# A change to a kernel

A Trainium2 kernel in raw Bass for eight cores. Each change is traced through the code before it is run; then its result is given, and at the end why.

## The inputs

From the reference program:

~~~python
kernel_name = 'mk_seq_postln_d1_jaxref_2048_a02b2d'
def setup_inputs(seed: int = 0):
    np.random.seed(seed)
    _w = jnp.asarray
    def _L0_attn_setup():
        import jax, jax.numpy as jnp
        import numpy as np
        B, S, D, H = (4, 2048, 2048, 16)
        DH = D // H
        key = jax.random.key(seed)
        ks = jax.random.split(key, 11)
        p = 0.02
        return {'x': jax.random.normal(ks[0], (B, S, D), jnp.float32), 'Wq': jax.random.normal(ks[1], (D, D), jnp.float32) * p, 'bq': jax.random.normal(ks[2], (D,), jnp.float32) * p, 'Wk': jax.random.normal(ks[3], (D, D), jnp.float32) * p, 'bk': jax.random.normal(ks[4], (D,), jnp.float32) * p, 'Wv': jax.random.normal(ks[5], (D, D), jnp.float32) * p, 'bv': jax.random.normal(ks[6], (D,), jnp.float32) * p, 'Wo': jax.random.normal(ks[7], (D, D), jnp.float32) * p, 'bo': jax.random.normal(ks[8], (D,), jnp.float32) * p, 'spiral_weight': jax.random.normal(ks[9], (H,), jnp.float32), 'helix_rotation': jax.random.normal(ks[10], (D,), jnp.float32)}
    _L0_attn_in = _L0_attn_setup()
    def _L0_ffn_setup():
        import jax, jax.numpy as jnp
        import numpy as np
        L, N, E, H, K = (2048, 8, 2048, 8192, 8)
        key = jax.random.key(seed)
        ks = jax.random.split(key, 6)
        return {'x': jax.random.normal(ks[0], (L, N, E), dtype=jnp.float32), 'proj1': jax.random.normal(ks[1], (H, E), dtype=jnp.float32) * 0.02, 'proj1_bias': jax.random.normal(ks[2], (H,), dtype=jnp.float32) * 0.02, 'proj2': jax.random.normal(ks[3], (E, H), dtype=jnp.float32) * 0.02, 'proj2_bias': jax.random.normal(ks[4], (E,), dtype=jnp.float32) * 0.02, 'gate_w': jax.random.normal(ks[5], (E, K), dtype=jnp.float32)}
    _L0_ffn_in = _L0_ffn_setup()
    _d = {
        "L0_attn_x": _L0_attn_in["x"],
        "L0_attn_Wq": _L0_attn_in["Wq"],
        "L0_attn_bq": _L0_attn_in["bq"],
        "L0_attn_Wk": _L0_attn_in["Wk"],
        "L0_attn_bk": _L0_attn_in["bk"],
        "L0_attn_Wv": _L0_attn_in["Wv"],
        "L0_attn_bv": _L0_attn_in["bv"],
        "L0_attn_Wo": _L0_attn_in["Wo"],
        "L0_attn_bo": _L0_attn_in["bo"],
        "L0_attn_spiral_weight": _L0_attn_in["spiral_weight"],
        "L0_attn_helix_rotation": _L0_attn_in["helix_rotation"],
        "L0_ffn_proj1": _L0_ffn_in["proj1"],
        "L0_ffn_proj1_bias": _L0_ffn_in["proj1_bias"],
        "L0_ffn_proj2": _L0_ffn_in["proj2"],
        "L0_ffn_proj2_bias": _L0_ffn_in["proj2_bias"],
        "L0_ffn_gate_w": _L0_ffn_in["gate_w"],
    }
    _x0 = _d["L0_attn_x"]
    _d["L0_attn_x"] = jax.random.normal(jax.random.fold_in(jax.random.key(seed), 1), (4, 2048, 2048), dtype=_x0.dtype)
    del _x0
    return _d
~~~

## The kernel

This version passes the check below. Parts that the changes do not touch are left out, as marked.

~~~python
import contextlib
import math
import numpy as np
import ml_dtypes
import concourse.bass as bass
import concourse.mybir as mybir
from concourse.bass_utils import run_bass_kernel_spmd
F32 = mybir.dt.float32
BF16 = mybir.dt.bfloat16
AF = mybir.ActivationFunctionType
ALU = mybir.AluOpType
AX = mybir.AxisListType
BF = ml_dtypes.bfloat16
PI = math.pi
RSQRT_DH = 1.0 / math.sqrt(128.0)
EPS = 1e-5
NRING = 6
G_P2 = 64
def ring(n):
    return n % NRING
def ring_full(n):
    return 16 * (n // NRING + 1)
def jobs(h):
    return 10 if h < 13 else 6 if h < 15 else 0
def per_step(h):
    return 10 if h < 13 else 8
def norm_step(h):
    return 12 if h < 13 else 13
def turn(h, tc):
    return 18 * h - (h > 0) + tc + (h > 0 and tc > 2) + (h < 15 and tc > norm_step(h))
WO_DONE = [(1, 2, 3, 4)] * 2 + [(3, 4, 1, 2)] + [(1, 2, 3, 4)] * 5
TR_BANK = [4, 6, 0, 4, 0, 4, 0, 4]
def build():
    nc = bass.Bass("TRN2", target_bir_lowering=False)
    xtc = nc.dram_tensor("xtc", [16, 128, 2048], F32, kind="ExternalInput").ap()
    xn = nc.dram_tensor("xn", [1024, 2048], F32, kind="ExternalInput").ap()
    wqt = nc.dram_tensor("wqt", [16, 128, 2048], F32, kind="ExternalInput").ap()
    wkt = nc.dram_tensor("wkt", [16, 128, 2048], F32, kind="ExternalInput").ap()
    wvc = nc.dram_tensor("wvc", [16, 128, 2048], F32, kind="ExternalInput").ap()
    won = nc.dram_tensor("won", [16, 128, 2048], F32, kind="ExternalInput").ap()
    p1t = nc.dram_tensor("p1t", [64, 128, 2048], F32, kind="ExternalInput").ap()
    p2n = nc.dram_tensor("p2n", [4, 16, 128, 2048], F32, kind="ExternalInput").ap()
    bvr = nc.dram_tensor("bvr", [1, 2048], F32, kind="ExternalInput").ap()
    bor = nc.dram_tensor("bor", [1, 2048], F32, kind="ExternalInput").ap()
    b2r = nc.dram_tensor("b2r", [1, 2048], F32, kind="ExternalInput").ap()
    b1b = nc.dram_tensor("b1b", [128, 64], F32, kind="ExternalInput").ap()
    consts = nc.dram_tensor("consts", [128, 72], F32, kind="ExternalInput").ap()
    ident = nc.dram_tensor("ident", [128, 128], BF16, kind="ExternalInput").ap()
    x1_scr = nc.dram_tensor("x1_scr", [1024, 2048], F32, kind="Internal").ap()
    r2_scr = nc.dram_tensor("r2_scr", [1024, 512], F32, kind="Internal").ap()
    out = nc.dram_tensor("out", [1024, 2048], F32, kind="ExternalOutput").ap()
    with contextlib.ExitStack() as ctx:
        def sbuf(name, shape, dt, **kw):
            return ctx.enter_context(nc.sbuf_tensor(name, shape, dt, **kw))
        def sem(name):
            return ctx.enter_context(nc.semaphore(name))
        H = sbuf("H", [128, 65536], BF16, is_transpose_dest=True)
        X = sbuf("X", [128, 16384], BF16)
        W = sbuf("W", [128, NRING * 2048], BF16)
        wslab = [W[:, i * 2048:(i + 1) * 2048] for i in range(NRING)]
        b2_bc = sbuf("b2_bc", [128, 2048], F32)
        bo_bc = sbuf("bo_bc", [128, 2048], F32)
        ident_sb = sbuf("ident_sb", [128, 128], BF16)
        ln_st = [sbuf(f"ln_st{i}", [128, 24], F32) for i in range(8)]
        ln_mv = [sbuf(f"ln_mv{i}", [128, 2], F32) for i in range(8)]
        ln_sd = [sbuf(f"ln_sd{i}", [128, 1], F32) for i in range(8)]
        ln_rs = [sbuf(f"ln_rs{i}", [128, 1], F32) for i in range(8)]
        ln_nm = [sbuf(f"ln_nm{i}", [128, 1], F32) for i in range(8)]
        eps_sb = sbuf("eps_sb", [128, 1], F32)
        pool_a = [H[:, 49152 + i * 1024:49152 + (i + 1) * 1024] for i in range(16)]
# ... lines 71 to 74 left out
        rec = X[:, 11264:13312].bitcast(F32)
        avraw = X[:, 13312:15360].bitcast(F32)
        sq_q = X[:, 15360:16384]
# ... lines 78 to 81 left out
        xb = [H[:, 16384 + i * 4096:20480 + i * 4096].bitcast(F32) for i in range(3)]
# ... lines 83 to 104 left out
        b1_sb = sbuf("b1_sb", [128, 64], F32)
        ones_sq_sb = sbuf("ones_sq_sb", [128, 128], BF16)
        onesf_sb = sbuf("onesf_sb", [128, 128], F32)
        nmax = sbuf("nmax", [128, 2], F32)
# ... lines 109 to 115 left out
        ps = ctx.enter_context(nc.psum_tensor("ps", [128, 4096], F32))
        bank = [ps[:, i * 512:(i + 1) * 512] for i in range(8)]
        pair = [ps[:, 0:1024], ps[:, 1024:2048]]
        ps_av = ps[:, 2048:3072]
        s_bias, s_late = sem("s_bias"), sem("s_late")
        s_bo = sem("s_bo")
        s_bv = [sem("s_bv0"), sem("s_bv1")]
        s_b2 = sem("s_b2")
        s_x = [sem(f"s_x{i}") for i in range(16)]
        s_wk, s_wq = sem("s_wk"), sem("s_wq")
        s_wv = [sem(f"s_wv{i}") for i in range(4)]
        s_w = [sem(f"s_w{i}") for i in range(NRING)]
        s_wo = [sem(f"s_wo{i}") for i in range(16)]
        s_wl = [sem(f"s_wl{i}") for i in range(4)]
        s_xb = [sem(f"s_xb{i}") for i in range(3)]
# ... lines 131 to 135 left out
        pe_k, pe_q, pe_v = sem("pe_k"), sem("pe_q"), sem("pe_v")
        pe_nsum, pe_nall = sem("pe_nsum"), sem("pe_nall")
        pe_sc, pe_av, pe_den = sem("pe_sc"), sem("pe_av"), sem("pe_den")
        pe_wo, pe_tr = sem("pe_wo"), sem("pe_tr")
        pe_f1, pe_p2, pe_f2 = sem("pe_f1"), sem("pe_p2"), sem("pe_f2")
        a_trig, a_k, a_q = sem("a_trig"), sem("a_k"), sem("a_q")
        a_ksq, a_qsq, a_exp = sem("a_ksq"), sem("a_qsq"), sem("a_exp")
        a_av, a_den = sem("a_av"), sem("a_den")
        a_sd1, a_x1 = sem("a_sd1"), sem("a_x1")
        a_xt, a_gelu, a_sd2 = sem("a_xt"), sem("a_gelu"), sem("a_sd2")
        a_out = sem("a_out")
        d_trig, d_const, d_v = sem("d_trig"), sem("d_const"), sem("d_v")
        d_nsel, d_nprod = sem("d_nsel"), sem("d_nprod")
        d_acc, d_hl, d_norm = sem("d_acc"), sem("d_hl"), sem("d_norm")
        d_r1 = sem("d_r1")
# ... lines 151 to 155 left out
        def x_t(c, i):
            return H[:, c * 8192 + i * 512:c * 8192 + (i + 1) * 512]
        def v_blk(c, b):
            o = 32768 + (c % 2) * 8192 + b * 512
            return H[:, o:o + 512]
        def half(i, n=1024):
            return slice(i * n, (i + 1) * n)
        block = ctx.enter_context(nc.Block())
        @block.sync
        def _(e):
            e.dma_start(out=consts_sb[:], in_=consts[:]).then_inc(s_bias, 16)
            for c in range(4):
                if c == 1:
                    e.wait_ge(d_v, 8)
                    e.dma_start(out=b1_sb[:], in_=b1b[:]).then_inc(s_late, 16)
                    e.dma_start(out=ident_sb[:], in_=ident[:]).then_inc(s_late, 16)
                    e.dma_start(out=bo_bc[:], in_=bor.to_broadcast([128, 2048]),
                                ).then_inc(s_bo, 16)
                if c >= 2:
                    e.wait_ge(d_v, 16 * (c - 1))
# ... lines 176 to 178 left out
            e.wait_ge(pe_v, 64)
            e.wait_ge(pe_q, 32)
            e.wait_ge(pe_sc, 248)
            for s in range(3):
                e.dma_start(out=xb[s], in_=xn[s * 128:(s + 1) * 128, :]).then_inc(s_xb[s], 16)
            e.wait_ge(d_v, 64)
            e.wait_ge(pe_den, 16)
            e.dma_start(out=b2_bc[:], in_=b2r.to_broadcast([128, 2048])).then_inc(s_b2, 16)
            for s in range(8):
                e.wait_ge(a_x1, s + 1)
                e.dma_start(out=x1_scr[s * 128:(s + 1) * 128, :],
                            in_=xb[s % 3]).then_inc(s_x1w[s % 3], 16)
                if s + 3 < 8:
                    e.wait_ge(s_x1w[s % 3], 16 * (s // 3 + 1))
                    e.dma_start(out=xb[s % 3],
                                in_=xn[(s + 3) * 128:(s + 4) * 128, :],
                                ).then_inc(s_xb[s % 3], 16)
            e.wait_ge(s_x1w[0], 48)
            e.wait_ge(s_x1w[1], 48)
            e.wait_ge(s_x1w[2], 32)
            def x1_load(n):
                p, s = divmod(n, 8)
                e.dma_start(out=x1ld[n % 4],
                            in_=x1_scr[s * 128:(s + 1) * 128, half(p, 512)],
                            ).then_inc(s_x1r[n % 4], 16)
# ... lines 204 to 231 left out
        def _(e):
            def load(dst, src, done):
                e.dma_start(out=dst, in_=src, max_dma_last_dim=8192).then_inc(done, 16)
            load(wslab[0], wkt[0], s_wk)
            for g in range(4):
                load(H[:, half(g, 2048)], xtc[g], s_x[g])
# ... lines 238 to 271 left out
            def slab(n, src):
                load(wslab[ring(n)], src, s_w[ring(n)])
# ... lines 274 to 296 left out
        def _(t):
            def k_mm(c, i, b):
                return t.matmul(bank[b], wslab[0][:, half(i, 128)], x_t(c, i),
                                start=(i == 0), stop=(i == 15))
            def q_mm(c, i, b):
                return t.matmul(bank[b], wslab[1][:, half(i, 128)], x_t(c, i),
                                start=(i == 0), stop=(i == 15))
            def v_mm(blk, i, b):
                return t.matmul(bank[b], x_t(blk // 4, i)[:, half(blk % 4, 128)],
                                wslab[2 + i // 4][:, half(i % 4, 512)],
                                start=(i == 0), stop=(i == 15))
            def norm_sums(h, dst):
                t.wait_ge(a_ksq, 2 * (h + 1))
                t.wait_ge(a_qsq, h + 1)
                for c in range(4):
                    t.matmul(dst[32 * c:32 * c + 32, 0:512], ones_sq_sb[:, 0:32],
                             hl[:, half(c, 512)], start=True, stop=True)
                for c in range(2):
                    ins = t.matmul(dst[64 * c:64 * c + 64, 512:1024],
                                   ones_sq_sb[:, 0:64], sq_q[:, half(c, 512)],
                                   start=True, stop=True)
                ins.then_inc(pe_nsum, 1)
            def norm_all(h, dst):
                t.wait_ge(d_nsel, h + 1)
                t.matmul(dst[:, 0:8], onesf_sb[:], nsel[:], start=True,
                         stop=True).then_inc(pe_nall, 1)
            for g in range(4):
                t.wait_ge(s_x[g], 16)
                if g == 0:
                    t.wait_ge(s_wk, 16)
# ... lines 327 to 340 left out
            for g in range(4):
# ... lines 342 to 350 left out
                for b, to in ((4, 0), (5, 2), (6, 3), (7, 1)):
# ... lines 352 to 360 left out
                    if g == 3:
                        ins.then_inc(pe_v, 1)
            def k_job(c, b):
                for i in range(16):
                    if i % 4 == 0:
                        t.wait_ge(s_x[4 * c + i // 4], 16)
                    ins = k_mm(c, i, b)
                ins.then_inc(pe_k, 1)
            def v_job(blk, b):
                for i in range(16):
                    ins = v_mm(blk, i, b)
                ins.then_inc(pe_v, 1)
            t.wait_ge(d_v, 3)
            k_job(2, 4)
            t.wait_ge(d_v, 4)
            v_job(8, 5)
            t.wait_ge(a_k, 3)
            v_job(9, 4)
            t.wait_ge(d_v, 9)
            k_job(3, 5)
            t.wait_ge(d_v, 10)
            v_job(10, 4)
            t.wait_ge(d_v, 7)
            norm_sums(0, pair[1])
            t.wait_ge(a_k, 4)
            v_job(11, 5)
            norm_all(0, pair[1])
            t.wait_ge(s_late, 32)
            def filler(h, u):
                j, i = divmod(u, 16)
                b = 6 + j % 2
                if i == 0:
                    if j < 2:
                        if h == 0:
                            t.wait_ge((a_k, a_q)[j], 2)
                        elif h <= 13:
                            t.wait_ge(d_v, 4 * h + 11 + j)
                        else:
                            t.wait_ge(a_q, 2 * h + 1 + j)
                    elif j < 6:
                        t.wait_ge(a_k, 4 * (h + 1) + j - 1)
                    elif j < 8:
                        t.wait_ge(a_q, 2 * (h + 1) + j - 5)
                    else:
                        t.wait_ge(d_v, 4 * h + j + 5)
                if u == 0:
                    t.wait_ge(s_wk, 16 * (h + 2))
                if u == 64:
                    t.wait_ge(s_wq, 16 * (h + 2))
                if j == 6 and h % 4 == 1 and i % 4 == 0:
                    t.wait_ge(s_wv[i // 4], 16 * (h // 4 + 2))
                if j < 4:
                    ins = k_mm(j, i, b)
                elif j < 6:
                    ins = q_mm(j - 4, i, b)
                else:
                    ins = v_mm((12 + 4 * h + j - 6) % 16, i, b)
                if i == 15:
                    ins.then_inc(pe_k if j < 4 else pe_q if j < 6 else pe_v, 1)
            def fill(h, u0, u1):
                for u in range(u0, min(u1, 16 * jobs(h))):
                    filler(h, u)
            def p_v(n):
                h, tc = divmod(n, 16)
                t.wait_ge(a_exp, n + 1)
                if tc == 0 and h > 0:
                    t.wait_ge(a_av, h)
                if h % 4 == 0 and tc in (0, 12, 13, 14, 15):
                    t.wait_ge(d_v, 4 * h + max(12, tc + 1))
                for sc in range(2):
                    ins = t.matmul(bank[4 + sc], v_blk(h // 4, tc)[:, half(h % 4, 128)],
                                   pbuf[n % 3][:, half(sc, 512)],
                                   start=(tc == 0), stop=(tc == 15))
                ins.then_inc(pe_av, 1)
            def denom(h, dst):
                t.wait_ge(d_hl, h + 1)
                for sc in range(2):
                    for part in range(2):
                        ins = t.matmul(dst[:, half(sc, 512)], ones_sq_sb[:],
                                       hl[:, half(2 * part + sc, 512)],
                                       start=(part == 0), stop=(part == 1))
                ins.then_inc(pe_den, 1)
            def wo_ready(d):
                t.wait_ge(s_wo[d], 16)
                t.wait_ge(d_norm, d + 1)
            def wo_mm(s, d, c):
                ins = t.matmul(bank[s * 4 + c], pool_a[d][:, half(s, 128)],
                               wo_sb[d][:, half(c, 512)], start=(d == 0), stop=(d == 15))
                if d == 15:
                    ins.then_inc(pe_wo, 1)
            for h in range(16):
                t.wait_ge(a_k, 4 * (h + 1))
                t.wait_ge(a_q, 2 * (h + 1))
                for tc in range(16):
# ... lines 455 to 476 left out
                    if tc == 2 and h > 0:
                        t.wait_ge(a_exp, n)
                        denom(h - 1, pair[(k + 1) % 2])
                    if tc == norm_step(h) and h < 15:
                        t.wait_ge(a_exp, n)
                        norm_sums(h + 1, pair[(k + 1) % 2])
                    if tc == norm_step(h) + 1 and h < 15:
# ... lines 484 to 486 left out
                    if h == 15 and tc >= 2:
# ... lines 488 to 492 left out
                    if n > 0:
                        p_v(n - 1)
                    fill(h, u + per_step(h) // 2, u + per_step(h))
            p_v(255)
            def transposes(s, b0):
                t.wait_ge(d_x1bf, s + 1)
                for k in range(2):
                    dst = bank[b0 + k].bitcast(BF16)
                    for i in range(8):
                        c = (k * 8 + i) * 128
                        ins = t.transpose(dst[:, i * 128:(i + 1) * 128],
                                          x1bf[s % 2][:, c:c + 128], ident_sb[:])
                    ins.then_inc(pe_tr, 1)
            t.wait_ge(a_av, 16)
            for d in range(8):
                for c in (0, 1):
                    wo_mm(1, d, c)
            t.wait_ge(a_exp, 255)
            denom(15, pair[(turn(15, 15) + 1) % 2])
            for d in range(8, 14):
                for c in (0, 1):
                    wo_mm(1, d, c)
            t.wait_ge(a_exp, 256)
            t.wait_ge(a_den, 16)
            for d in range(14):
                for c in range(4):
# ... lines 519 to 524 left out
            for s in range(2, 8):
                for c in ((2, 3, 0, 1) if s == 2 else range(4)):
                    b = (s % 2) * 4 + c
                    t.wait_ge(d_r1, 4 * (s - 2) + c + 1)
                    if s == 2 and c == 1:
                        t.wait_ge(d_r1, 6)
                        transposes(0, 4)
                    if s == 3 and c % 2 == 0:
                        t.wait_ge(a_xt, 2 + c)
                    if s > 3 and c == 0:
                        t.wait_ge(a_xt, 2 * (s - 1))
                    for d in range(16):
                        ins = t.matmul(bank[b], pool_a[d][:, half(s, 128)],
                                       wo_sb[d][:, half(c, 512)],
                                       start=(d == 0), stop=(d == 15))
                    ins.then_inc(pe_wo, 1)
                    if s == 2 and c == 1:
                        t.wait_ge(d_r1, 8)
                        transposes(1, 6)
                    if s > 2 and c == 1:
                        transposes(s - 1, TR_BANK[s - 1])
            def f1(ho, c, b):
                for i in range(16):
                    ins = t.matmul(bank[b], wslab[ring(ho)][:, half(i, 128)],
                                   X[:, i * 1024 + c * 512:i * 1024 + (c + 1) * 512],
                                   start=(i == 0), stop=(i == 15))
                return ins
            t.wait_ge(s_w[0], ring_full(0))
            t.wait_ge(a_xt, 14)
            f1(0, 0, 0)
            t.wait_ge(s_w[1], ring_full(1))
            f1(1, 0, 2)
            t.wait_ge(d_r1, 32)
            transposes(7, TR_BANK[7])
            t.wait_ge(a_xt, 16)
            f1(0, 1, 1).then_inc(pe_f1, 1)
            f1(1, 1, 3).then_inc(pe_f1, 1)
            for ho in range(2, 64):
                b0 = 2 * (ho % 4)
                t.wait_ge(s_w[ring(ho)], ring_full(ho))
                if ho >= 4:
                    t.wait_ge(a_gelu, ho - 3)
                for i in range(16):
                    for c in range(2):
                        ins = t.matmul(bank[b0 + c], wslab[ring(ho)][:, half(i, 128)],
                                       X[:, i * 1024 + c * 512:i * 1024 + (c + 1) * 512],
                                       start=(i == 0), stop=(i == 15))
                ins.then_inc(pe_f1, 1)
            for p in range(4):
                groups = ([[2 * i, 2 * i + 1] for i in range(8)] if p < 3 else
# ... lines 575 to 601 left out
        def _(a):
# ... lines 603 to 608 left out
            def k_out(h, c):
                a.wait_ge(pe_k, 4 * h + c + 1)
                a.activation(out=kbuf[h % 2][:, half(c, 512)], in_=k_from(h, c),
                             func=AF.Identity, scale=sinv[:, h:h + 1],
                             bias=bks[:, h:h + 1]).then_inc(a_k, 1)
            def q_out(h, c):
                a.wait_ge(pe_q, 2 * h + c + 1)
                a.activation(out=qbuf[h % 2][:, half(c, 512)], in_=q_from(h, c),
                             func=AF.Identity, scale=qsc[:, h:h + 1],
                             bias=bqs[:, h:h + 1]).then_inc(a_q, 1)
            def k_from(h, c):
                return bank[(0, 6, 4, 5)[c]] if h == 0 else bank[6 + c % 2]
            def q_from(h, c):
                return bank[(1, 7)[c]] if h == 0 else bank[6 + c % 2]
            def k_square(h, i):
                a.wait_ge(a_k, 4 * h + 2 * i + 2)
                a.activation(out=hl[:, half(i)], in_=kbuf[h % 2][:, half(i)],
                             func=AF.Square).then_inc(a_ksq, 1)
            def q_square(h):
                a.wait_ge(a_q, 2 * h + 2)
                a.activation(out=sq_q, in_=qbuf[h % 2],
                             func=AF.Square).then_inc(a_qsq, 1)
            def p_v_out(h):
                a.wait_ge(pe_av, 16 * (h + 1))
                if h > 0:
                    a.wait_ge(d_norm, h)
                a.activation(out=avraw, in_=ps_av, func=AF.Copy).then_inc(a_av, 1)
            def denom_out(h, src):
                a.wait_ge(pe_den, h + 1)
                a.activation(out=rec, in_=src, func=AF.Copy).then_inc(a_den, 1)
# ... lines 639 to 676 left out
            denom_out(15, pair[(turn(15, 15) + 1) % 2])
            def xt_copy(s):
                for k in range(2):
                    a.wait_ge(pe_tr, 2 * s + k + 1)
                    a.activation(
                        out=X[:, k * 8192:(k + 1) * 8192].rearrange(
                            "p (i c) -> p i c", c=1024)[:, :, half(s, 128)],
                        in_=bank[TR_BANK[s] + k].bitcast(BF16).rearrange(
                            "p (i c) -> p i c", c=128),
                        func=AF.Copy).then_inc(a_xt, 1)
            for s in range(8):
                if s > 2:
# ... lines 689 to 693 left out
                if s == 7:
                    xt_copy(7)
                a.activation(out=xb[s % 3], in_=xb[s % 3], func=AF.Identity,
                             scale=ln_rs[s][:], bias=ln_nm[s][:]).then_inc(a_x1, 1)
                if s == 1:
                    xt_copy(0)
                    xt_copy(1)
            a.wait_ge(s_late, 32)
            for ho in range(64):
                a.wait_ge(pe_f1, ho + 1)
                if ho == 16:
                    a.wait_ge(s_x1w[0], 48)
                    a.wait_ge(s_x1w[1], 48)
                    a.wait_ge(s_x1w[2], 32)
                a.activation(out=hid[ho], in_=ps[:, half(ho % 4)], func=AF.Gelu,
                             bias=b1_sb[:, ho:ho + 1]).then_inc(a_gelu, 1)
            for s in range(8):
                a.wait_ge(d_mv2, s + 1)
# ... lines 712 to 718 left out
        def _(v):
# ... lines 720 to 746 left out
            def v_out(m, b):
                c = m // 16
                v.wait_ge(pe_v, m + 1)
                if m % 16 == 0:
                    v.wait_ge(s_bv[c % 2], 16 * (c // 2 + 1))
                    if c >= 2:
                        v.wait_ge(pe_av, 64 * (c - 1))
                v.tensor_add(v_blk(c, m % 16), bank[b], bv_bc[c % 2]).then_inc(d_v, 1)
            def norm_pick(h, src):
                v.wait_ge(pe_nsum, h + 1)
                v.tensor_reduce(nmax[:], src.rearrange("p (n f) -> p n f", n=2), AX.X,
                                ALU.max)
                v.drain()
                v.tensor_scalar(nsel[:, 0:4], pick8_sb[:, 0:4], nmax[:, 0:1], None, ALU.mult)
                v.tensor_scalar(nsel[:, 4:8], pick8_sb[:, 4:8], nmax[:, 1:2], None,
                                ALU.mult).then_inc(d_nsel, 1)
            def norm_out(h, src):
                v.wait_ge(pe_nall, h + 1)
                v.tensor_reduce(nbc[:], src[:, 0:8].rearrange("p (n f) -> p n f", n=2),
                                AX.X, ALU.max)
                v.drain()
                if h > 0:
                    v.wait_ge(g_root, h)
                v.tensor_scalar(nprod[:], nbc[:, 0:1], nbc[:, 1:2], 1e-30, ALU.mult,
                                ALU.add).then_inc(d_nprod, 1)
            def recip(h, i):
                v.wait_ge(a_den, h + 1)
                v.reciprocal(rec[:, half(i, 256)], rec[:, half(i, 256)])
            def normalise(h):
                v.wait_ge(a_av, h + 1)
                v.drain()
                v.tensor_mul(pool_a[h], avraw, rec).then_inc(d_norm, 1)
            for m in range(11):
                v_out(m, ((2, 3, 4, 5), (0, 2, 3, 1), (5, 4, 4))[m // 4][m % 4])
            norm_pick(0, pair[1])
            v_out(11, 5)
            norm_out(0, pair[1])
            for h in range(16):
                for tc in range(16):
# ... lines 786 to 790 left out
                    if tc == 1:
                        v.wait_ge(a_exp, n + 1)
                        v.drain()
                        v.tensor_add(acc, pbuf[(n - 1) % 3], pbuf[n % 3]).then_inc(d_acc, 2)
                    if tc > 1:
                        v.wait_ge(a_exp, n + 1)
                        v.drain()
                        v.tensor_add(acc, acc, pbuf[n % 3]).then_inc(d_acc, 1)
                    if h > 0 and 3 <= tc <= 6:
                        recip(h - 1, tc - 3)
                    if h > 0 and tc == 7:
                        normalise(h - 1)
                    for j in range(6, jobs(h)):
# ... lines 804 to 810 left out
            for i in range(4):
                recip(15, i)
            normalise(15)
            def add_bo(s, c):
                if c == 0:
                    v.wait_ge(s_xb[s % 3], 16 * (s // 3 + 1))
                v.tensor_add(xb[s % 3][:, half(c, 512)], xb[s % 3][:, half(c, 512)],
                             bo_bc[:, half(c, 512)])
            v.wait_ge(s_bo, 16)
            for s in range(3):
                for c in range(4):
                    add_bo(s, c)
            v.drain()
            for s in range(8):
                for c in range(4):
                    v.wait_ge(pe_wo, 4 * s + WO_DONE[s][c])
                    v.tensor_add(xb[s % 3][:, half(c, 512)], bank[(s % 2) * 4 + c],
                                 xb[s % 3][:, half(c, 512)]).then_inc(d_r1, 1)
                    v.drain()
                    v.bn_stats(ln_st[s][:, c * 6:(c + 1) * 6], xb[s % 3][:, half(c, 512)])
                    if c == 2 and 2 <= s < 7:
                        add_bo(s + 1, 0)
                        add_bo(s + 1, 1)
# ... lines 834 to 845 left out
                if 2 <= s < 7:
                    add_bo(s + 1, 2)
                    add_bo(s + 1, 3)
                    v.drain()
            v.wait_ge(s_b2, 16)
            def add_b2(n):
                v.wait_ge(s_x1r[n % 4], 16 * (n // 4 + 1))
                v.tensor_add(x1ld[n % 4], x1ld[n % 4], b2_bc[:, half(n // 8, 512)])
# ... lines 854 to 885 left out
def stage_inputs(L0_attn_x, L0_attn_Wq, L0_attn_bq, L0_attn_Wk, L0_attn_bk,
# ... lines 887 to 892 left out
    def slabs(W, oc, ec):
        A = np.asarray(W, f).T
        return np.ascontiguousarray(
            A.reshape(ec, 128, oc, 128).transpose(2, 1, 0, 3)
        ).reshape(oc, 128, ec * 128)
    def chunks(A):
        return np.ascontiguousarray(
            A.reshape(4, 4, 128, 4, 512).transpose(3, 0, 2, 1, 4)
        ).reshape(16, 128, 2048)
# ... lines 902 to 905 left out
    def by_head(a):
        return np.asarray(a, f).reshape(16, 128).T
    consts = np.concatenate(
        [by_head(L0_attn_helix_rotation), by_head(L0_attn_bq), by_head(L0_attn_bk),
         np.tile(np.asarray(L0_attn_spiral_weight, f), (128, 1)), pick8], axis=1)
# ... lines 911 to 930 left out
        b, half = divmod(c, 2)
# ... lines 932 to 939 left out
def kernel(**inputs):
    in_maps = stage_inputs(**inputs)
    nc = build()
    res = run_bass_kernel_spmd(nc, in_maps, core_ids=list(range(8)))
    out = np.empty((4, 2048, 2048), np.float32)
    for c in range(8):
        b, half = divmod(c, 2)
        out[b, half * 1024:(half + 1) * 1024, :] = res.results[c]["out"]
    return out
~~~

## The check

Each version is built for the chip and then run in the instruction-level simulator with its race detector on. The run must end, and the outputs must be finite and agree with the reference within bounds. A version can fail by a data race, a semaphore race, a deadlock, NaN or inf, wrong values, a read of memory that it has not written, or a refusal by the build. The simulator fills memory that was never written with NaN and refuses most reads of bytes that still belong to an earlier tile.

## Change 1, to the kernel above

~~~diff
--- before.py
+++ after.py
@@ -28,8 +28,7 @@
     return 12 if h < 13 else 13
 def turn(h, tc):
     return 18 * h - (h > 0) + tc + (h > 0 and tc > 2) + (h < 15 and tc > norm_step(h))
-WO_DONE = [(1, 2, 3, 4)] * 2 + [(3, 4, 1, 2)] + [(1, 2, 3, 4)] * 5
-TR_BANK = [4, 6, 0, 4, 0, 4, 0, 4]
+TR_BANKS = [(6, 7), (0, 1), (2, 3), (6, 7), (2, 3), (6, 7), (2, 3), (1, 3)]
 def build():
     nc = bass.Bass("TRN2", target_bir_lowering=False)
     xtc = nc.dram_tensor("xtc", [16, 128, 2048], F32, kind="ExternalInput").ap()
@@ -46,6 +45,7 @@
     b1b = nc.dram_tensor("b1b", [128, 64], F32, kind="ExternalInput").ap()
     consts = nc.dram_tensor("consts", [128, 72], F32, kind="ExternalInput").ap()
     ident = nc.dram_tensor("ident", [128, 128], BF16, kind="ExternalInput").ap()
+    xbo_scr = nc.dram_tensor("xbo_scr", [1024, 2048], F32, kind="Internal").ap()
     x1_scr = nc.dram_tensor("x1_scr", [1024, 2048], F32, kind="Internal").ap()
     r2_scr = nc.dram_tensor("r2_scr", [1024, 512], F32, kind="Internal").ap()
     out = nc.dram_tensor("out", [1024, 2048], F32, kind="ExternalOutput").ap()
@@ -63,9 +63,9 @@
         ident_sb = sbuf("ident_sb", [128, 128], BF16)
         ln_st = [sbuf(f"ln_st{i}", [128, 24], F32) for i in range(8)]
         ln_mv = [sbuf(f"ln_mv{i}", [128, 2], F32) for i in range(8)]
-        ln_sd = [sbuf(f"ln_sd{i}", [128, 1], F32) for i in range(8)]
-        ln_rs = [sbuf(f"ln_rs{i}", [128, 1], F32) for i in range(8)]
-        ln_nm = [sbuf(f"ln_nm{i}", [128, 1], F32) for i in range(8)]
+        ln_cols = sbuf("ln_cols", [128, 24], F32)
+        ln_sd, ln_rs, ln_nm = [[ln_cols[:, k * 8 + i:k * 8 + i + 1] for i in range(8)]
+                               for k in range(3)]
         eps_sb = sbuf("eps_sb", [128, 1], F32)
         pool_a = [H[:, 49152 + i * 1024:49152 + (i + 1) * 1024] for i in range(16)]
         kbuf = [X[:, i * 2048:(i + 1) * 2048] for i in range(2)]
@@ -74,6 +74,8 @@
         acc = X[:, 9216:11264].bitcast(F32)
         rec = X[:, 11264:13312].bitcast(F32)
         avraw = X[:, 13312:15360].bitcast(F32)
+        rec15 = H[:, 28672:30720].bitcast(F32)
+        avraw15 = H[:, 30720:32768].bitcast(F32)
         sq_q = X[:, 15360:16384]
         hl = b2_bc[:, 0:1024].bitcast(BF16)
         bv_bc = [b2_bc[:, 1024 + i * 512:1536 + i * 512] for i in range(2)]
@@ -105,6 +107,7 @@
         b1_sb = sbuf("b1_sb", [128, 64], F32)
         ones_sq_sb = sbuf("ones_sq_sb", [128, 128], BF16)
         onesf_sb = sbuf("onesf_sb", [128, 128], F32)
+        xpiece = [sbuf(f"xpiece{i}", [128, 512], F32) for i in range(2)]
         nmax = sbuf("nmax", [128, 2], F32)
         nsel = sbuf("nsel", [128, 8], F32)
         nbc = sbuf("nbc", [128, 2], F32)
@@ -122,6 +125,9 @@
         s_bv = [sem("s_bv0"), sem("s_bv1")]
         s_b2 = sem("s_b2")
         s_x = [sem(f"s_x{i}") for i in range(16)]
+        s_xp = [sem("s_xp0"), sem("s_xp1")]
+        s_xbo = [sem("s_xbo0"), sem("s_xbo1")]
+        s_wk0 = [sem(f"s_wk0_{i}") for i in range(4)]
         s_wk, s_wq = sem("s_wk"), sem("s_wq")
         s_wv = [sem(f"s_wv{i}") for i in range(4)]
         s_w = [sem(f"s_w{i}") for i in range(NRING)]
@@ -147,7 +153,7 @@
         d_trig, d_const, d_v = sem("d_trig"), sem("d_const"), sem("d_v")
         d_nsel, d_nprod = sem("d_nsel"), sem("d_nprod")
         d_acc, d_hl, d_norm = sem("d_acc"), sem("d_hl"), sem("d_norm")
-        d_r1 = sem("d_r1")
+        d_xbo, d_r1 = sem("d_xbo"), sem("d_r1")
         d_mv1, d_x1bf = sem("d_mv1"), sem("d_x1bf")
         d_r2, d_mv2, d_nm2 = sem("d_r2"), sem("d_mv2"), sem("d_nm2")
         d_out = sem("d_out")
@@ -164,23 +170,43 @@
         @block.sync
         def _(e):
             e.dma_start(out=consts_sb[:], in_=consts[:]).then_inc(s_bias, 16)
-            for c in range(4):
-                if c == 1:
-                    e.wait_ge(d_v, 8)
-                    e.dma_start(out=b1_sb[:], in_=b1b[:]).then_inc(s_late, 16)
-                    e.dma_start(out=ident_sb[:], in_=ident[:]).then_inc(s_late, 16)
-                    e.dma_start(out=bo_bc[:], in_=bor.to_broadcast([128, 2048]),
-                                ).then_inc(s_bo, 16)
-                if c >= 2:
-                    e.wait_ge(d_v, 16 * (c - 1))
+            def load_bv(c):
                 e.dma_start(out=bv_bc[c % 2],
                             in_=bvr[:, half(c, 512)].to_broadcast([128, 512]),
                             ).then_inc(s_bv[c % 2], 16)
+            e.wait_ge(s_x[1], 16)
+            load_bv(0)
+            e.wait_ge(d_v, 12)
+            load_bv(1)
+            e.dma_start(out=b1_sb[:], in_=b1b[:]).then_inc(s_late, 16)
+            e.dma_start(out=ident_sb[:], in_=ident[:]).then_inc(s_late, 16)
+            e.dma_start(out=bo_bc[:], in_=bor.to_broadcast([128, 2048]),
+                        ).then_inc(s_bo, 16)
+            for i in range(33):
+                if i == 8:
+                    e.wait_ge(d_v, 16)
+                    load_bv(2)
+                if i == 20:
+                    e.wait_ge(d_v, 32)
+                    load_bv(3)
+                if i < 32:
+                    if i >= 2:
+                        e.wait_ge(s_xbo[i % 2], 16 * (i // 2))
+                    e.dma_start(out=xpiece[i % 2][:],
+                                in_=xn[half(i // 4, 128), half(i % 4, 512)],
+                                ).then_inc(s_xp[i % 2], 16)
+                if i > 0:
+                    e.wait_ge(d_xbo, i)
+                    e.dma_start(out=xbo_scr[half((i - 1) // 4, 128), half((i - 1) % 4, 512)],
+                                in_=xpiece[(i - 1) % 2][:]).then_inc(s_xbo[(i - 1) % 2], 16)
+            e.wait_ge(s_xbo[0], 256)
+            e.wait_ge(s_xbo[1], 256)
             e.wait_ge(pe_v, 64)
             e.wait_ge(pe_q, 32)
             e.wait_ge(pe_sc, 248)
             for s in range(3):
-                e.dma_start(out=xb[s], in_=xn[s * 128:(s + 1) * 128, :]).then_inc(s_xb[s], 16)
+                e.dma_start(out=xb[s],
+                            in_=xbo_scr[s * 128:(s + 1) * 128, :]).then_inc(s_xb[s], 16)
             e.wait_ge(d_v, 64)
             e.wait_ge(pe_den, 16)
             e.dma_start(out=b2_bc[:], in_=b2r.to_broadcast([128, 2048])).then_inc(s_b2, 16)
@@ -191,7 +217,7 @@
                 if s + 3 < 8:
                     e.wait_ge(s_x1w[s % 3], 16 * (s // 3 + 1))
                     e.dma_start(out=xb[s % 3],
-                                in_=xn[(s + 3) * 128:(s + 4) * 128, :],
+                                in_=xbo_scr[(s + 3) * 128:(s + 4) * 128, :],
                                 ).then_inc(s_xb[s % 3], 16)
             e.wait_ge(s_x1w[0], 48)
             e.wait_ge(s_x1w[1], 48)
@@ -232,8 +258,8 @@
         def _(e):
             def load(dst, src, done):
                 e.dma_start(out=dst, in_=src, max_dma_last_dim=8192).then_inc(done, 16)
-            load(wslab[0], wkt[0], s_wk)
             for g in range(4):
+                load(wslab[0][:, half(g, 512)], wkt[0][:, half(g, 512)], s_wk0[g])
                 load(H[:, half(g, 2048)], xtc[g], s_x[g])
                 load(wslab[2 + g], wvc[g], s_wv[g])
             load(wslab[1], wqt[0], s_wq)
@@ -321,9 +347,8 @@
                 t.matmul(dst[:, 0:8], onesf_sb[:], nsel[:], start=True,
                          stop=True).then_inc(pe_nall, 1)
             for g in range(4):
+                t.wait_ge(s_wk0[g], 16)
                 t.wait_ge(s_x[g], 16)
-                if g == 0:
-                    t.wait_ge(s_wk, 16)
                 for i in range(4 * g, 4 * g + 4):
                     ins = k_mm(0, i, 0)
                 if g == 3:
@@ -366,10 +391,11 @@
                         t.wait_ge(s_x[4 * c + i // 4], 16)
                     ins = k_mm(c, i, b)
                 ins.then_inc(pe_k, 1)
-            def v_job(blk, b):
-                for i in range(16):
+            def v_job(blk, b, i0=0, i1=16):
+                for i in range(i0, i1):
                     ins = v_mm(blk, i, b)
-                ins.then_inc(pe_v, 1)
+                if i1 == 16:
+                    ins.then_inc(pe_v, 1)
             t.wait_ge(d_v, 3)
             k_job(2, 4)
             t.wait_ge(d_v, 4)
@@ -377,15 +403,13 @@
             t.wait_ge(a_k, 3)
             v_job(9, 4)
             t.wait_ge(d_v, 9)
-            k_job(3, 5)
+            v_job(10, 5)
             t.wait_ge(d_v, 10)
-            v_job(10, 4)
-            t.wait_ge(d_v, 7)
+            k_job(3, 4)
+            t.wait_ge(d_v, 11)
+            v_job(11, 5, 0, 11)
             norm_sums(0, pair[1])
-            t.wait_ge(a_k, 4)
-            v_job(11, 5)
-            norm_all(0, pair[1])
-            t.wait_ge(s_late, 32)
+            v_job(11, 5, 11, 16)
             def filler(h, u):
                 j, i = divmod(u, 16)
                 b = 6 + j % 2
@@ -404,7 +428,7 @@
                     else:
                         t.wait_ge(d_v, 4 * h + j + 5)
                 if u == 0:
-                    t.wait_ge(s_wk, 16 * (h + 2))
+                    t.wait_ge(s_wk, 16 * (h + 1))
                 if u == 64:
                     t.wait_ge(s_wq, 16 * (h + 2))
                 if j == 6 and h % 4 == 1 and i % 4 == 0:
@@ -484,86 +508,103 @@
                         norm_all(h + 1, pair[(k + 1) % 2])
                     u = per_step(h) * tc
                     fill(h, u, u + per_step(h) // 2)
+                    if n == 0:
+                        norm_all(0, pair[1])
                     if h == 15 and tc >= 2:
                         if tc == 2:
                             t.wait_ge(a_q, 32)
                         wo_ready(tc - 2)
                         for c in (2, 3):
                             wo_mm(1, tc - 2, c)
+                    if n == 255:
+                        t.wait_ge(a_exp, 255)
+                        for d in range(3):
+                            for c in (0, 1):
+                                wo_mm(0, d, c)
                     if n > 0:
                         p_v(n - 1)
                     fill(h, u + per_step(h) // 2, u + per_step(h))
+            for d in range(3, 8):
+                for c in (0, 1):
+                    wo_mm(0, d, c)
             p_v(255)
-            def transposes(s, b0):
+            def transposes(s):
                 t.wait_ge(d_x1bf, s + 1)
                 for k in range(2):
-                    dst = bank[b0 + k].bitcast(BF16)
+                    dst = bank[TR_BANKS[s][k]].bitcast(BF16)
                     for i in range(8):
                         c = (k * 8 + i) * 128
                         ins = t.transpose(dst[:, i * 128:(i + 1) * 128],
                                           x1bf[s % 2][:, c:c + 128], ident_sb[:])
                     ins.then_inc(pe_tr, 1)
+            for d in range(8, 14):
+                for c in (0, 1):
+                    wo_mm(0, d, c)
             t.wait_ge(a_av, 16)
-            for d in range(8):
+            for d in range(14):
                 for c in (0, 1):
                     wo_mm(1, d, c)
-            t.wait_ge(a_exp, 255)
-            denom(15, pair[(turn(15, 15) + 1) % 2])
-            for d in range(8, 14):
-                for c in (0, 1):
-                    wo_mm(1, d, c)
-            t.wait_ge(a_exp, 256)
+                if d == 5:
+                    t.wait_ge(a_exp, 256)
+                    denom(15, pair[1])
             t.wait_ge(a_den, 16)
             for d in range(14):
-                for c in range(4):
+                for c in (2, 3):
                     wo_mm(0, d, c)
             for d in range(14, 16):
                 wo_ready(d)
                 for s in range(2):
                     for c in range(4):
                         wo_mm(s, d, c)
+            t.wait_ge(s_late, 32)
             for s in range(2, 8):
-                for c in ((2, 3, 0, 1) if s == 2 else range(4)):
-                    b = (s % 2) * 4 + c
+                for c in range(4):
                     t.wait_ge(d_r1, 4 * (s - 2) + c + 1)
-                    if s == 2 and c == 1:
-                        t.wait_ge(d_r1, 6)
-                        transposes(0, 4)
-                    if s == 3 and c % 2 == 0:
-                        t.wait_ge(a_xt, 2 + c)
-                    if s > 3 and c == 0:
+                    if s == 3 and c == 2:
+                        t.wait_ge(a_xt, 2)
+                    if s == 4 and c == 0:
+                        t.wait_ge(a_xt, 4)
+                    if s >= 4 and c == 2:
                         t.wait_ge(a_xt, 2 * (s - 1))
                     for d in range(16):
-                        ins = t.matmul(bank[b], pool_a[d][:, half(s, 128)],
+                        ins = t.matmul(bank[(s % 2) * 4 + c], pool_a[d][:, half(s, 128)],
                                        wo_sb[d][:, half(c, 512)],
                                        start=(d == 0), stop=(d == 15))
                     ins.then_inc(pe_wo, 1)
-                    if s == 2 and c == 1:
+                    if s == 2 and c == 3:
                         t.wait_ge(d_r1, 8)
-                        transposes(1, 6)
-                    if s > 2 and c == 1:
-                        transposes(s - 1, TR_BANK[s - 1])
+                        transposes(0)
+                    if s == 3 and c == 1:
+                        t.wait_ge(d_r1, 10)
+                        transposes(1)
+                    if s == 3 and c == 3:
+                        transposes(2)
+                    if s >= 4 and c == 2:
+                        transposes(s - 1)
             def f1(ho, c, b):
                 for i in range(16):
                     ins = t.matmul(bank[b], wslab[ring(ho)][:, half(i, 128)],
                                    X[:, i * 1024 + c * 512:i * 1024 + (c + 1) * 512],
                                    start=(i == 0), stop=(i == 15))
                 return ins
-            t.wait_ge(s_w[0], ring_full(0))
-            t.wait_ge(a_xt, 14)
-            f1(0, 0, 0)
-            t.wait_ge(s_w[1], ring_full(1))
-            f1(1, 0, 2)
-            t.wait_ge(d_r1, 32)
-            transposes(7, TR_BANK[7])
+            for ho in range(4):
+                t.wait_ge(s_w[ho], ring_full(ho))
+                if ho == 0:
+                    t.wait_ge(a_xt, 8)
+                if ho == 1:
+                    t.wait_ge(a_xt, 14)
+                if ho == 2:
+                    t.wait_ge(d_r1, 29)
+                if ho == 3:
+                    transposes(7)
+                f1(ho, 0, 2 * ho)
             t.wait_ge(a_xt, 16)
-            f1(0, 1, 1).then_inc(pe_f1, 1)
-            f1(1, 1, 3).then_inc(pe_f1, 1)
-            for ho in range(2, 64):
+            for ho in range(4):
+                f1(ho, 1, 2 * ho + 1).then_inc(pe_f1, 1)
+            for ho in range(4, 64):
                 b0 = 2 * (ho % 4)
                 t.wait_ge(s_w[ring(ho)], ring_full(ho))
-                if ho >= 4:
-                    t.wait_ge(a_gelu, ho - 3)
+                t.wait_ge(a_gelu, ho - 3)
                 for i in range(16):
                     for c in range(2):
                         ins = t.matmul(bank[b0 + c], wslab[ring(ho)][:, half(i, 128)],
@@ -617,7 +658,7 @@
                              func=AF.Identity, scale=qsc[:, h:h + 1],
                              bias=bqs[:, h:h + 1]).then_inc(a_q, 1)
             def k_from(h, c):
-                return bank[(0, 6, 4, 5)[c]] if h == 0 else bank[6 + c % 2]
+                return bank[(0, 6, 4, 4)[c]] if h == 0 else bank[6 + c % 2]
             def q_from(h, c):
                 return bank[(1, 7)[c]] if h == 0 else bank[6 + c % 2]
             def k_square(h, i):
@@ -630,12 +671,12 @@
                              func=AF.Square).then_inc(a_qsq, 1)
             def p_v_out(h):
                 a.wait_ge(pe_av, 16 * (h + 1))
-                if h > 0:
+                if 0 < h < 15:
                     a.wait_ge(d_norm, h)
-                a.activation(out=avraw, in_=ps_av, func=AF.Copy).then_inc(a_av, 1)
+                a.activation(out=avraw if h < 15 else avraw15, in_=ps_av, func=AF.Copy).then_inc(a_av, 1)
             def denom_out(h, src):
                 a.wait_ge(pe_den, h + 1)
-                a.activation(out=rec, in_=src, func=AF.Copy).then_inc(a_den, 1)
+                a.activation(out=rec if h < 15 else rec15, in_=src, func=AF.Copy).then_inc(a_den, 1)
             k_out(0, 0)
             q_out(0, 0)
             k_out(0, 1)
@@ -674,30 +715,28 @@
                         if tc == norm_step(h) - 2:
                             q_square(h + 1)
             p_v_out(15)
-            denom_out(15, pair[(turn(15, 15) + 1) % 2])
+            denom_out(15, pair[1])
             def xt_copy(s):
                 for k in range(2):
                     a.wait_ge(pe_tr, 2 * s + k + 1)
                     a.activation(
                         out=X[:, k * 8192:(k + 1) * 8192].rearrange(
                             "p (i c) -> p i c", c=1024)[:, :, half(s, 128)],
-                        in_=bank[TR_BANK[s] + k].bitcast(BF16).rearrange(
+                        in_=bank[TR_BANKS[s][k]].bitcast(BF16).rearrange(
                             "p (i c) -> p i c", c=128),
                         func=AF.Copy).then_inc(a_xt, 1)
             for s in range(8):
-                if s > 2:
+                if s > 1:
                     xt_copy(s - 1)
                 a.wait_ge(d_mv1, s + 1)
                 a.activation(out=ln_sd[s][:], in_=ln_mv[s][:, 1:2], func=AF.Sqrt,
                              bias=eps_sb[:]).then_inc(a_sd1, 1)
                 a.wait_ge(d_x1bf, s + 1)
-                if s == 7:
-                    xt_copy(7)
                 a.activation(out=xb[s % 3], in_=xb[s % 3], func=AF.Identity,
                              scale=ln_rs[s][:], bias=ln_nm[s][:]).then_inc(a_x1, 1)
                 if s == 1:
                     xt_copy(0)
-                    xt_copy(1)
+            xt_copy(7)
             a.wait_ge(s_late, 32)
             for ho in range(64):
                 a.wait_ge(pe_f1, ho + 1)
@@ -771,15 +810,21 @@
                                 ALU.add).then_inc(d_nprod, 1)
             def recip(h, i):
                 v.wait_ge(a_den, h + 1)
-                v.reciprocal(rec[:, half(i, 256)], rec[:, half(i, 256)])
+                r = rec if h < 15 else rec15
+                v.reciprocal(r[:, half(i, 256)], r[:, half(i, 256)])
             def normalise(h):
                 v.wait_ge(a_av, h + 1)
                 v.drain()
-                v.tensor_mul(pool_a[h], avraw, rec).then_inc(d_norm, 1)
-            for m in range(11):
-                v_out(m, ((2, 3, 4, 5), (0, 2, 3, 1), (5, 4, 4))[m // 4][m % 4])
-            norm_pick(0, pair[1])
-            v_out(11, 5)
+                v.tensor_mul(pool_a[h], avraw if h < 15 else avraw15,
+                             rec if h < 15 else rec15).then_inc(d_norm, 1)
+            def add_bo(i):
+                v.wait_ge(s_xp[i % 2], 16 * (i // 2 + 1))
+                v.tensor_add(xpiece[i % 2][:], xpiece[i % 2][:],
+                             bo_bc[:, half(i % 4, 512)]).then_inc(d_xbo, 1)
+            for m in range(12):
+                v_out(m, ((2, 3, 4, 5), (0, 2, 3, 1), (5, 4, 5, 5))[m // 4][m % 4])
+                if m == 10:
+                    norm_pick(0, pair[1])
             norm_out(0, pair[1])
             for h in range(16):
                 for tc in range(16):
@@ -796,10 +841,14 @@
                         v.wait_ge(a_exp, n + 1)
                         v.drain()
                         v.tensor_add(acc, acc, pbuf[n % 3]).then_inc(d_acc, 1)
-                    if h > 0 and 3 <= tc <= 6:
+                    if 0 < h < 15 and 3 <= tc <= 6:
                         recip(h - 1, tc - 3)
-                    if h > 0 and tc == 7:
+                    if 0 < h < 15 and tc == 7:
                         normalise(h - 1)
+                    if 0 < h < 12 and 8 <= tc <= 10 and 3 * h + tc < 43:
+                        if h == 1 and tc == 8:
+                            v.wait_ge(s_bo, 16)
+                        add_bo(3 * h + tc - 11)
                     for j in range(6, jobs(h)):
                         if tc == (16 * j + 15) // per_step(h):
                             v_out(6 + 4 * h + j, 6 + j % 2)
@@ -808,29 +857,18 @@
                         v.tensor_copy(hl[:, half(0)], acc)
                         v.drain()
                         v.tensor_sub(hl[:, half(1)], acc, hl[:, half(0)]).then_inc(d_hl, 1)
-            for i in range(4):
-                recip(15, i)
-            normalise(15)
-            def add_bo(s, c):
-                if c == 0:
-                    v.wait_ge(s_xb[s % 3], 16 * (s // 3 + 1))
-                v.tensor_add(xb[s % 3][:, half(c, 512)], xb[s % 3][:, half(c, 512)],
-                             bo_bc[:, half(c, 512)])
-            v.wait_ge(s_bo, 16)
-            for s in range(3):
+            for h in (14, 15):
+                for i in range(4):
+                    recip(h, i)
+                normalise(h)
+            for s in range(8):
+                v.wait_ge(s_xb[s % 3], 16 * (s // 3 + 1))
                 for c in range(4):
-                    add_bo(s, c)
-            v.drain()
-            for s in range(8):
-                for c in range(4):
-                    v.wait_ge(pe_wo, 4 * s + WO_DONE[s][c])
+                    v.wait_ge(pe_wo, 4 * s + c + 1)
                     v.tensor_add(xb[s % 3][:, half(c, 512)], bank[(s % 2) * 4 + c],
                                  xb[s % 3][:, half(c, 512)]).then_inc(d_r1, 1)
                     v.drain()
                     v.bn_stats(ln_st[s][:, c * 6:(c + 1) * 6], xb[s % 3][:, half(c, 512)])
-                    if c == 2 and 2 <= s < 7:
-                        add_bo(s + 1, 0)
-                        add_bo(s + 1, 1)
                 v.drain()
                 v.bn_aggr(ln_mv[s][:], ln_st[s][:]).then_inc(d_mv1, 1)
                 v.wait_ge(a_sd1, s + 1)
@@ -843,10 +881,6 @@
                     v.wait_ge(pe_tr, 2 * (s - 1))
                 v.tensor_scalar(x1bf[s % 2], xb[s % 3], ln_rs[s][:], ln_nm[s][:],
                                 ALU.mult, ALU.add).then_inc(d_x1bf, 1)
-                if 2 <= s < 7:
-                    add_bo(s + 1, 2)
-                    add_bo(s + 1, 3)
-                    v.drain()
             v.wait_ge(s_b2, 16)
             def add_b2(n):
                 v.wait_ge(s_x1r[n % 4], 16 * (n // 4 + 1))
~~~

### Trace

1. The hunks, in order.
 - `TR_BANKS` replaces `WO_DONE` and `TR_BANK`: bank pairs for the transposes.
 - `xbo_scr` is a new DRAM scratch; `ln_cols` packs 24 one-column tensors.
 - `rec15` is `H[28672:30720]`, `avraw15` is `H[30720:32768]`; `xpiece` adds two [128,512] F32 buffers.
 - New semaphores: `s_xp`, `s_xbo`, `s_wk0`, `d_xbo`.
 - Sync: bv loads move, a 33-trip loop stages x+bo in DRAM, and xb is loaded from `xbo_scr`.
 - Load queue: slab 0 arrives in quarters.
 - PE prologue: banks 4/5 reordered, `v_job(11)` split, `norm_all(0)` moved to n=0.
 - PE tail: `wo_mm(0,..)` starts at n=255, denom(15) uses `pair[1]`, transposes and the first f1 jobs are reordered.
 - ScalarE: bank of `k_out(0,3)`, buffers for head 15, order of `xt_copy`.
 - VectorE: `add_bo` during heads 1 to 11, normalise(14) after the loop, no `add_bo` in the tail.

2. Space. The large tensors are H 131072, X 32768, W 24576, b2_bc 8192, bo_bc 8192: 204800 bytes. The Trainium skill's SBUF page gives about 208 KiB usable, so about 8,000 remain. Printed small ones, rounded up to 32 bytes: ident 256, ln_st 768, ln_mv 256, ln_cols 96, eps 32, b1 256, ones_sq 256, onesf 512, nmax, nsel and nbc 96, consts 288: 2816. `xpiece` adds 4096, giving 6912. That leaves about 1,100 for the unseen small tensors (lines 83 to 104 and 109 to 115). Packing 24 columns frees up to 672 if each is padded to 32. The total cannot be fully formed; no overflow is shown.

3. Staging loop. Trip 0 loads piece 0. Trip 1 loads piece 1, waits `d_xbo` 1, stores piece 0. Trip 2 waits `s_xbo[0]` 16, so piece 0 has left before its buffer is refilled. Trip 32 waits `d_xbo` 32 and stores piece 31. Each `s_xbo` gets 16 stores, 256, as waited. Does VectorE give 32 adds? The index is `3*h + tc - 11`: h=1 gives 0,1,2; h=6 gives 15,16,17; h=11 gives 30,31, and tc=10 is cut by `< 43`. Exactly 32. Each semaphore has one DMA in flight at a time, since load i+2 waits for store i.

4. Can the loop hold back the bv loads? `load_bv(2)` at i=8 follows `d_xbo` 7, reached at h=3; its reader is m=32, at h=5 (`6 + 4*h + j`). `load_bv(3)` at i=20 follows `d_xbo` 19, at h=7; its reader m=48 comes at h=9. Overwrites are guarded by `d_v` 16 and 32. `load_bv(1)` follows `d_v` 12, which needs only `bv_bc[0]`. `s_bo` is issued after it and first needed at h=1, tc=8. No cycle.

5. Slab quarters. `k_mm(0,i,0)` for i in 4g..4g+3 reads columns 512g to 512g+511, the piece signalled by `s_wk0[g]`. Slab 0 no longer counts on `s_wk`, so the first reload makes it 16, and `16 * (h + 1)` at h=0 matches.

6. Prologue banks. Bank 4: `d_v` 3, k_job(2); `a_k` 3, v_job(9); `d_v` 10 (m=9 read), k_job(3), read by `k_from(0,3)` = bank 4. Bank 5: `d_v` 4, v 8; `d_v` 9, v 10; `d_v` 11, v 11. VectorE's list (5,4,5,5) agrees. `norm_sums(0)` inside v 11 writes banks 2 and 3 only, so its start flags leave bank 5's open group alone. The dropped `d_v` 7 is covered by 11, and the dropped `a_k` 4 guarded bank 5, which `k_job(3)` no longer uses. VectorE runs norm_pick after m=10, before v_out(11); PE needs nothing from it to finish v 11.

7. `norm_all(0)` at n=0. Score 0 uses `turn(0,0)` = 0, `pair[0]`; norm_all writes bank 2, after `d_nsel` says norm_pick has read it. Fills before it wait for `a_k` 2 and `s_wk` 16, not for an exp. Could score 0 wait for `d_nprod`, or score 1 fail to? Those waits are in left-out lines 455 to 476. Score 1 takes `pair[1]` after the norm exactly as before in PE order, so only a wait at n=0 would hurt, and none is printed.

8. Head 15 buffers. What reads `H[28672:32768]`? It is the end of x_t chunk 3. `avraw15` is written after `pe_av` 256, and matmuls finish in program order by the skill's TensorE page, so the projections have read it. xb ends at 28672. Other aliases (x1bf, wo_sb) are left out. If x1bf lives there, its first write follows normalise(15) on the same engine with drains between. `rec` and `avraw` keep head 14 until normalise(14): denom_out(15) and p_v_out(15) write elsewhere, so dropping `d_norm` 15 is sound. `wo_ready(13)` needs `d_norm` 14, given at h=14, tc=7; `wo_ready(14)` comes after the loop. No cycle.

9. n=255. `turn(15,15)` = 270-1+15+1 = 285, odd, so score 255 is in banks 2,3 and score 254 in banks 0,1. `a_exp` 255 says the latter is read before `wo_mm(0,0,0)` and `wo_mm(0,0,1)`. Banks 4,5 wait for `a_av` 16. denom(15) into `pair[1]` waits for `a_exp` 256; banks 2,3 reopen after `a_den` 16. Each (s,c) gets d 0 to 15 once, starting at d=0, and `pe_wo` rises in order 1 to 8, matching `4 * s + c + 1`.

10. Wo tail. s=2 uses banks 0-3. transposes(0) to 6,7 follows `d_r1` 8. At s=3, transposes(1) to 0,1 follows `d_r1` 10 (s=2, c=0,1 read); c=2 waits `a_xt` 2. transposes(2) to 2,3 waits `d_x1bf` 3, hence `d_r1` 12. s=4: c=0 waits `a_xt` 4, c=2 waits 6; transposes(3) to 6,7 after `d_x1bf` 4. s=5: c=2 waits 8; transposes(4) to 2,3. s=7: c=2 waits 12; transposes(6) to 2,3.

11. Is there a cycle with ScalarE? At s=2 it runs xt_copy(1) first, needing `pe_tr` 4, which needs `d_r1` 10; VectorE reaches that inside s=2 before waiting on `a_sd1` 3. At s=3 xt_copy(2) needs `pe_tr` 6, which needs `d_x1bf` 3, already past. x1bf(s) waits `pe_tr` 2(s-1): x1bf(2) needs transposes(0), which needs only `d_r1` 8. At s=7 xt_copy(6) needs `d_x1bf` 7. No cycle.

12. First f1 jobs. Token columns 0-511 need xt_copy 0 to 3, `a_xt` 8. Bank 0 was read before `d_x1bf` 7. Bank 2 waits `a_xt` 14, bank 4 waits `d_r1` 29, and bank 6 follows transposes(7), whose `d_x1bf` 8 implies `d_r1` 32. transposes(7) writes banks 1,3: bank 1 is evacuated, bank 3 is copied by `a_xt` 14. The second halves use 1,3,5,7 after `a_xt` 16. The first Gelu waits for `pe_f1` 1, after both halves.

13. The removed tail `add_bo`: each `tensor_add` now reads xb after its own `s_xb` wait, and both `s_xbo` 256 waits precede the xb loads, so bo is added once. `s_late` 32 moved, but still precedes the first transpose.

14. Weighing. No printed line gives a fault. The riskiest new access is the scalar write of `rec15`/`avraw15` over x_t, closed by `a.wait_ge(pe_av, 16 * (h + 1))`. What remains is the exact SBUF total, the hidden aliases of that region and the hidden wait at score 0. The forecast is a pass.

Verdict before the run: it passes the check (chance of passing: 80 in 100).

### Result

The version passed the check. It also gave the right result on a Trainium2 chip.

## Why change 1 passed

A near version failed with a data race:

~~~text
PsumBankConflict: PSUM bank conflict (core 0): Activation READ(ps) and the earlier PE WRITE(ps) both use PSUM bank 5, partitions 0-31, and nothing orders them: the earlier instruction is PE instruction #276 and engine Activation is only synchronized with PE instructions through #272.
Prior Instruction I-1129 :  PE Matmult out=[dt.float32@ps_set+2560:[[4096, 128], [1, 512]]] in=[dt.bfloat16@W_set+5632:[[12288, 128], [1, 512]], dt.bfloat16@H_set+18304:[[65536, 128], [1, 128]]] start_tensor_calc=False stop_tensor_calc=False tile_size=(128, 128) tile_position=(0, 0) 
[cut]
~~~

From that version to this one:

~~~diff
--- before.py
+++ after.py
@@ -659,5 +659,5 @@
                              bias=bqs[:, h:h + 1]).then_inc(a_q, 1)
             def k_from(h, c):
-                return bank[(0, 6, 4, 5)[c]] if h == 0 else bank[6 + c % 2]
+                return bank[(0, 6, 4, 4)[c]] if h == 0 else bank[6 + c % 2]
             def q_from(h, c):
                 return bank[(1, 7)[c]] if h == 0 else bank[6 + c % 2]
~~~

The place most easily broken is the prologue's move of key chunk 3. The change issues `k_job(3, 4)`, so its sum lies in bank 4, and `return bank[(0, 6, 4, 4)[c]]` makes ScalarE read bank 4. Its wait on `pe_k` 4 covers the last matmul of that job. Meanwhile `v_job(11, 5, 0, 11)` fills bank 5, which `t.wait_ge(d_v, 11)` has freed from block 10.

The near version kept `(0, 6, 4, 5)`. Its message names bank 5 (`ps_set+2560`, 5 × 512). `W_set+5632` is `wslab[2]` at column 1536, i = 3, and `H_set+18304` is chunk 2, i = 3, block 11. So PE #276 is the fourth matmul of `v_job(11)`. ScalarE was synchronized only through #272, which fits the last matmul of `k_job(3)` (likely, as four matmuls follow it). It read the open group of another job.

The deciding rule is in the message and on the skill's PSUM page: two engines on one bank and quadrant need an order. In the kernel before the change, `k_job(3, 5)` with `t.wait_ge(a_k, 4)` before `v_job(11, 5)` made bank 5 correct. The near version on a chip: not run.

The trace in hindsight. The forecast was right. Step 6 decided it: it put `k_job(3)` in bank 4 and matched it to `k_from(0,3)`. One wording is false: step 11, "needs only `d_r1` 8"; `transposes(0)` also follows `s_late` 32 and waits `d_x1bf` 1, which `d_r1` 8 already implies, so its conclusion stands. Steps 2 (unseen tensors, `consts_sb` width), 7 (the score waits) and 8 (aliases of the H region) rested on left-out lines. The result settles that the build fits and that the simulator found no fault there; the chip run gave the right result.

To carry over. When PSUM jobs are reordered between banks, check each consumer's bank table against the job's new bank, and that the wait freeing a bank names its last reader there.
